# A change to a kernel

A Trainium2 kernel in raw Bass. Each change is traced through the code before it is run; then its result is given, and at the end why.

## The inputs

The reference program's inputs, by name, type and shape:

~~~text
x: float32 [12500, 64]
src: int32 [212500]
dst: int32 [212500]
edge_attr_32: float32 [212500, 32]
edge_type_200: int32 [212500]
L0_gnn_r: float32 [200, 64]
L0_gnn_W: float32 [64, 64]
L1_gnn_W1: float32 [64, 160]
L1_gnn_b1: float32 [64]
L1_gnn_W2: float32 [64, 64]
L1_gnn_b2: float32 [64]
L1_gnn_w_ih: float32 [192, 64]
L1_gnn_w_hh: float32 [192, 64]
L1_gnn_b_ih: float32 [192]
L1_gnn_b_hh: float32 [192]
L2_gnn_W1: float32 [64, 128]
L2_gnn_b1: float32 [128]
L2_gnn_W2: float32 [128, 64]
L2_gnn_b2: float32 [64]
L2_gnn_eps: float32 [1]
L3_gnn_W_l: float32 [64, 64]
L3_gnn_b_l: float32 [64]
L3_gnn_W_r: float32 [64, 64]
~~~

## The kernel

This version passes the check below. Parts that the changes do not touch are left out, as marked.

~~~python
from contextlib import ExitStack
import concourse.bass as bass
from concourse import mybir
ALU = mybir.AluOpType
ACT = mybir.ActivationFunctionType
AX_X = mybir.AxisListType.X
F32 = mybir.dt.float32
BF16 = mybir.dt.bfloat16
I32 = mybir.dt.int32
P = 128
N_NODES = 12500
N_EDGES = 212500
# ... lines 13 to 15 left out
J = 104
# ... lines 17 to 19 left out
GROUPS = J // JG
# ... lines 21 to 23 left out
ST = K * P
SUPERS = -(-N_EDGES // ST)
SUPERS += SUPERS % 2
HALF = SUPERS // 2
# ... lines 28 to 42 left out
PACK = 2 * P
W = 80
ENDS = W + EDGE_F + 1
BASE_MAX = NP - P
EPS = 1e-5
RING = 4
TURNS = SUPERS // RING
LANDED = 16 * K
LAST_TILES = -(-N_EDGES // P) - (SUPERS - 1) * K
WORD = 4
GPS = 8
DSTEP = WORD * GPS
# ... lines 55 to 61 stand in the diff
PIECES = 8
PIECE_ENDS = (0, 12, 24, 36, 48, 60, 72, 85, JU)
HP = 13
RD = 4
UNITS_A = BLOCKS - 1
TURNS_A = 2 * UNITS_A
FIRST_A = TURNS - TURNS_A
TURNS_R = 1
FIRST_STEP = (FIRST_A - TURNS_R) * RING
JQ = 4
assert ENDS <= P and W % 16 == 0 and all((y * (1024 // (W // 16) + 1)) >> 10 == 16 * y // W for y in range(NP // 16))
# ... lines 73 to 79 stand in the diff
    if not (isinstance(value, int) and value <= 0):
        eng.wait_ge(sem, value)
# ... lines 82 to 92 left out
def gnn_kernel(nc, x_in, src_steps, src_rows, dst_rows, src_cols, dst_cols, edge_t, w0bd, w1ab, w1c, w2x, wihx, whx,
               w21, b21, w22, b22, eps_in, wl3, wr3b, out):
    with ExitStack() as ctx:
        def sb(c, name, shape, dt=F32):
            return c.enter_context(nc.sbuf_tensor(name, shape, dt))
        def psum(c, name, shape, dt=F32):
            return c.enter_context(nc.psum_tensor(name, shape, dt))
        def lasting_sem(name):
            return ctx.enter_context(nc.semaphore(name))
        stage_sems = []
        def sem(name):
            stage_sems.append(nc.alloc_semaphore(name=name))
            return stage_sems[-1]
# ... lines 106 to 109 left out
        u_tab = nc.dram_tensor("u_tab", [NP, F], F32).ap()
        dinv_tab = nc.dram_tensor("dinv_tab", [J, P], F32).ap()
        a_tab = nc.dram_tensor("a_tab", [NP, F], F32).ap()
        b_tab = nc.dram_tensor("b_tab", [NP, F], F32).ap()
        h2_tab = nc.dram_tensor("h2_tab", [NP, F], F32).ap()
        h3_tab = nc.dram_tensor("h3_tab", [NP, F], F32).ap()
        sorted_tab = nc.dram_tensor("sorted_tab", [SORTED_ROWS, ROW], F32).ap()
# ... lines 117 to 123 stand in the diff
            return tab[0:NP, :].rearrange("(j p) f -> p j f", p=P)
        x_nm = sb(ctx, "x_nm", [P, J, F])
# ... lines 126 to 135 left out
        ident = sb(ctx, "ident", [P, P])
# ... lines 137 to 154 left out
        def hold(eng, semaphore, value):
            if not (isinstance(value, int) and value <= 0):
                eng.wait_ge(semaphore, value)
                eng.sem_inc(passed, 1)
# ... lines 159 to 167 left out
        class Norm:
# ... lines 169 to 178 left out
            def center(self, dve, c):
                st, cc = self.st, self.chunks[c]
                width = cc.stop - cc.start
# ... lines 182 to 185 left out
            def variance(self, dve, c):
                st, cc = self.st, self.chunks[c]
                dve.wait_ge(squared, self.chunks_before + c + 1)
                width = cc.stop - cc.start
                self.small(dve, dve.tensor_reduce(st[:, 2, cc], self.sq[:, c % 2, 0:width, :], AX_X, ALU.add))
                dve.tensor_scalar(st[:, 3, cc], st[:, 2, cc], 1.0 / F, EPS, ALU.mult, ALU.add).then_inc(var_ready, 1)
            def rescale(self, dve, c):
                st, cc = self.st, self.chunks[c]
                width = cc.stop - cc.start
                dve.wait_ge(rooted, self.chunks_before + c + 1)
                self.small(dve, dve.reciprocal(st[:, 1, cc], st[:, 4, cc]))
                dve.scalar_tensor_tensor(out=h_nm[:, cc, :], in0=h_nm[:, cc, :], scalar=0.0,
                                         in1=st[:, 1, cc, None].to_broadcast([P, width, F]), op0=ALU.max,
                                         op1=ALU.mult).then_inc(normed, 1)
            def square(self, act, c):
                cc = self.chunks[c]
# ... lines 202 to 206 left out
            def root(self, act, c):
                cc = self.chunks[c]
                act.wait_ge(var_ready, self.chunks_before + c + 1)
                nc.scalar.activation(self.st[:, 4, cc], self.st[:, 3, cc], ACT.Sqrt).then_inc(rooted, 1)
            def store(self, sp, table):
                for c, cc in enumerate(self.chunks):
                    sp.wait_ge(normed, self.chunks_before + c + 1)
                    sp.dma_start(by_node(table)[:, cc, :], h_nm[:, cc, :]).then_inc(table_stored, 16)
# ... lines 215 to 220 left out
        with ExitStack() as ph:
# ... lines 222 to 226 left out
            ends = (32, 64, 92, J)
# ... lines 228 to 237 left out
            one_lo = sb(ph, "one_lo", [P, 2, K, P, 2], BF16)
# ... lines 239 to 281 left out
            with nc.Block() as block:
                @block.sync
                def _(sp):
# ... lines 285 to 295 left out
                    for c, end in enumerate(ends):
                        cc = slice(ends[c - 1] if c else 0, end)
# ... lines 298 to 368 left out
                def _(dve):
                    n = 0
                    def step(ins):
                        nonlocal n
                        n += 1
                        ins.then_inc(prep, 1)
# ... lines 375 to 451 left out
                    for c in range(2):
                        half = slice(c * HALF, (c + 1) * HALF)
# ... lines 454 to 547 left out
        with ExitStack() as ph:
# ... lines 549 to 558 left out
            one_lo = sb(ph, "one_lo0", [P, 2, K, P], BF16)
# ... lines 560 to 582 left out
            with nc.Block() as block:
                @block.sync
                def _(sp):
# ... lines 586 to 589 left out
                    def load_windows(r, s):
                        base, more = window_parts_of(s, sp)
# ... lines 592 to 596 left out
                    for i in first_loop_last(sp, TURNS):
                        for r in range(RING):
# ... lines 599 to 602 left out
                            base, more = window_parts_of(s, sp)
# ... lines 604 to 809 left out
                def _(pool):
                    for i in first_loop_last(pool, TURNS):
                        for r in range(RING):
                            s = RING * i + r
                            hold(pool, msg_copied, 2 * s + 2)
                            for k in range(tiles_of(s)):
                                if k % (K // 2) == 0:
                                    hold(pool, at_ready, 2 * s + k // (K // 2) + 1)
                                pool.indirect_dma_start(
                                    sorted_tab[:, :], bass.IndirectOffsetOnAxis(ap=row_at[:, r, k:k + 1], axis=0),
                                    msg[:, r, k, :], None).then_inc(sent[r], 16)
                    for r in range(RING):
                        pool.wait_ge(sent[r], LANDED * TURNS - 16 * (K - LAST_TILES) * (r == RING - 1))
        end_stage()
        early.close()
        with ExitStack() as ph:
# ... lines 826 to 841 left out
            ps_iota = psum(ph, "ps_iota0", [P, 4, P])
# ... lines 843 to 854 left out
            with nc.Block() as block:
                @block.sync
                def _(sp):
                    first_rows = sorted_tab.rearrange("(a s r) f -> a s (r f)", a=1, r=SPAN_ROWS)
                    sp.dma_start(heads[:, 0:SPANS, None], first_rows[:, :, F:ROW], allow_slow_non_contiguous=True).then_inc(heads_in, 16)
                    for i in first_then_loop(sp, SPAN_TURNS):
                        for r in range(RING):
                            s = RING * i + r
                            hold(sp, paired, s - RING + 1)
                            hold(sp, hot_ready[r % 2], 2 * i + r // 2 - 1)
                            hold(sp, sums_past, s - RING + 1)
                            sp.dma_start(landed_rows[:, r, :, :, :].rearrange("p g n f -> p (g n f)"),
                                         sorted_tab[bass.ds(s * SPAN_ROWS, SPAN_ROWS), :]
                                         .rearrange("(p n) f -> p (n f)", p=P)).then_inc(landed[r], 16)
                @block.gpsimd
                def _(pool):
                    for i in first_then_loop(pool, SPAN_TURNS):
                        for r in range(RING):
                            s = RING * i + r
                            b = r % 2
                            hold(pool, seg_main, s - 1)
                            hold(pool, seg_past, s - 1)
                            hold(pool, paired, s + 1)
                            pool.tensor_tensor(shares_of[:, b, :, :], pairs[:, b, :, 0, :], pairs[:, b, :, 1, :],
                                               ALU.add).then_inc(grouped, 1)
                @block.vector
                def _(dve):
# ... lines 882 to 885 left out
                    def accumulate(r, s):
                        b = r % 2
                        base, more = span_parts(s, dve)
# ... lines 889 to 908 left out
                        dve.sem_inc(sums_past, 1)
                    dve.tensor_copy(ps_iota[:, 0, :], iotab[:, :]).then_inc(iota_set, 1)
                    dve.memset(one_row[:, :], 1.0).then_inc(one_set, 1)
                    dve.memset(heads[:, SPANS:SPANS + 1], float(PAD_NODE)).then_inc(tail_set, 1)
# ... lines 913 to 916 left out
                    dve.tensor_tensor(more_r[:, 0, :], heads[:, 1:SPANS + 1], heads[:, 0:SPANS],
                                      ALU.subtract).then_inc(meta_step, 1)
# ... lines 919 to 923 left out
                    dve.scalar_tensor_tensor(out=span_meta[:, :], in0=heads[:, 0:SPANS], scalar=float(PACK2),
                                             in1=head_rows[:, 0, :], op0=ALU.mult, op1=ALU.add).then_inc(meta_step, 1)
# ... lines 926 to 928 left out
                    dve.tensor_tensor(more_r[:, 0, :], head_rows[:, 1, :], head_rows[:, 0, :],
                                      ALU.subtract).then_inc(meta_step, 1)
# ... lines 931 to 971 left out
                def _(pe):
# ... lines 973 to 977 left out
                    def further_products(b, s):
                        base, more = span_parts(s, pe)
# ... lines 980 to 985 left out
                        pe.sem_inc(seg_past, 1)
# ... lines 987 to 1005 left out
        meta_far = sb(ctx, "meta_far", [1, SUPERS], I32)
        cumx_far = sb(ctx, "cumx_far", [1, SUPERS], I32)
# ... lines 1008 to 1021 stand in the diff
            step_n = sb(ph, "step_n", [P, 3, TC])
            step_i = sb(ph, "step_i", [P, TC], I32)
            near = sb(ph, "near", [P, RING, ST], I32)
            near_below = sb(ph, "near_below", [P, 2, ST], BF16)
            start_f = sb(ph, "start_f", [P, TC])
            counts = sb(ph, "counts", [P, THRESHOLDS])
            ends = sb(ph, "plan_ends", [P, 2])
# ... lines 1029 to 1044 stand in the diff
                def _(sp):
                    sp.dma_start(dst_i, dst_rows.rearrange("(c p) e -> p c e", c=2)).then_inc(edges_in, 16)
                    sp.dma_start(src_i, src_rows.rearrange("c p e -> p c e")).then_inc(edges_in, 16)
                    sp.wait_ge(rec_ready, 1)
# ... lines 1049 to 1059 stand in the diff
                              channel_multiplier=WORD * THRESHOLDS).then_inc(limits, 1)
                    pool.wait_ge(near_at, 1)
                    for c in range(TC):
                        if c >= RING:
                            pool.wait_ge(near_counted, c - RING + 1)
# ... lines 1065 to 1072 stand in the diff
                                         stop=True)
                    last.then_inc(ends_turned, 1)
                    pe.wait_ge(flag_ready, 1)
                    pe.matmul(ps_flag[:, 0:2], ones[:, :], flags[:, 4:6], start=True, stop=True).then_inc(flag_spread, 1)
                @block.vector
                def _(dve):
                    n = 0
                    def step(ins):
                        nonlocal n
                        n += 1
                        ins.then_inc(plan, 1)
# ... lines 1084 to 1111 left out
                    dve.sem_inc(rec_ready, 1)
                    for c in range(TC):
                        dve.wait_ge(near_in[c % RING], 16 * (c // RING + 1))
                        dve.tensor_scalar(near_below[:, c % 2, :], near[:, c % RING, :], limit[:, c:c + 1], None,
                                          ALU.is_lt).then_inc(near_counted, 1)
                        dve.wait_ge(near_counted, c + 1)
                        step(dve.tensor_reduce(step_n[:, 2, c:c + 1], near_below[:, c % 2, :], AX_X, ALU.add))
                    settled()
# ... lines 1120 to 1135 stand in the diff
                    settled()
                    for c in range(2):
                        step(dve.tensor_tensor(flags[:, 4 + c:5 + c], flags[:, 1:2], flags[:, 2:3], ALU.mult))
                    settled()
                    dve.sem_inc(flag_ready, 1)
                    step(dve.tensor_scalar(turns_r[:, :], flags[:, 4:6], float(TURNS_R - FIRST_A), float(FIRST_A), ALU.mult,
                                           ALU.add))
                    dve.wait_ge(flag_spread, 1)
# ... lines 1144 to 1163 left out
                    step(dve.scalar_tensor_tensor(out=meta_far[:, :], in0=base_far[0:1, :], scalar=float(PACK),
                                                  in1=rows[:, 2, :], op0=ALU.mult, op1=ALU.add))
                    A, S = FIRST_A * RING, SUPERS
                    step(dve.tensor_tensor_scan(rows[:, 3, A:S], rows[:, 2, A:S], rows[:, 2, A:S], 0.0, ALU.add,
                                                ALU.bypass))
                    settled()
                    step(dve.tensor_tensor_scan(rows[:, 3, 0:A], rows[:, 2, 0:A], rows[:, 2, 0:A], rows[:, 3, S - 1:S],
# ... lines 1171 to 1178 stand in the diff
            LAG = 13
            ends = (7, 15, 22, GROUPS)
            norm = Norm(ph, 1, smalls_before=0 * CHUNKS, bounds=[0] + [e * JG for e in ends])
# ... lines 1182 to 1184 left out
            ps_out = psum(ph, "ps_out", [P, AB, 8, F])
            ps_ht = psum(ph, "ps_ht", [P, AB, 4, P])
# ... lines 1187 to 1193 left out
            with nc.Block() as block:
                @block.sync
                def _(sp):
                    load_first_indices(sp, 1, 0)
                    for g in range(GROUPS):
                        sp.wait_ge(ab_copied, g + 1)
                        for end, tab in enumerate((a_tab, b_tab)):
                            rows_of = tab[g * GN:(g + 1) * GN, :].rearrange("(j p) f -> p j f", p=P)
                            sp.dma_start(rows_of, ab[:, g % 3, end, :, :]).then_inc(ab_out[g % 3], 16)
                    for b in range(3):
                        sp.wait_ge(ab_out[b], 32 * len(range(b, GROUPS, 3)))
                @block.gpsimd
                def _(pool):
                    for g in range(GROUPS):
                        cols = slice(g * JG, (g + 1) * JG)
                        pool.wait_ge(upd_ready, g + 1)
                        pool.tensor_tensor(x_nm[:, cols, :], x_nm[:, cols, :], upd[:, g % 3, :, :],
                                           ALU.add).then_inc(x_updated, 1)
                @block.vector
                def _(dve):
                    for g in range(GROUPS):
# ... lines 1215 to 1217 left out
                        dve.tensor_tensor(upd[:, g % 3, :, :], ps_out[:, g % AB, 0:JG, :],
                                          dinv[:, g * JG:(g + 1) * JG, None].to_broadcast([P, JG, F]),
                                          ALU.mult).then_inc(upd_ready, 1)
# ... lines 1221 to 1267 left out
                def _(act):
                    def keep_h(g):
# ... lines 1270 to 1272 left out
                        nc.scalar.activation(h_t[:, g % AB, :, :], ps_ht[:, g % AB, 0:2, :],
                                             ACT.Copy).then_inc(turned_copied, 1)
                    def keep_ends(g):
# ... lines 1276 to 1278 left out
                        nc.scalar.activation(ab[:, g % 3, :, :, :].rearrange("p e (q c) f -> p q e (c f)", c=2),
                                             ps_ab[:, g % AB, :, :].rearrange("p q (e m) -> p q e m", e=2),
                                             ACT.Copy).then_inc(ab_copied, 1)
# ... lines 1282 to 1295 left out
        def gather_rows(pool, table, dest, landed, used):
            for i in first_loop_last(pool, TURNS):
                for r in range(RING):
# ... lines 1299 to 1301 left out
                    for k in range(tiles_of(s)):
                        pool.indirect_dma_start(
                            dest[:, r, k, :], None, table[:, :],
                            bass.IndirectOffsetOnAxis(ap=idx[:, r, k:k + 1], axis=0)).then_inc(landed[r], 16)
        end_stage()
        with ExitStack() as ph:
# ... lines 1308 to 1315 left out
            hot = sb(ph, "hot1", [P, 2, K, W])
            act_rows = sb(ph, "act_rows", [P, 2, K, F + 1])
# ... lines 1318 to 1329 stand in the diff
            ps_seg = psum(ph, "ps_seg1", [P, 4, P])
            ps_iota = psum(ph, "ps_iota1", [P, 4, P])
# ... lines 1332 to 1340 stand in the diff
            relx_ready, dstx_spread, hotx_ready, prex_done, segx_hot, segx_done = (
                sem(f"l1_{n}") for n in ("relx_ready", "dstx_spread", "hotx_ready", "prex_done", "segx_hot", "segx_done"))
            pre_main, pre_done, pre_added, act_ready, seg_main, acc_done = (
                sem(f"l1_{n}") for n in ("pre_main", "pre_done", "pre_added", "act_ready", "seg_main", "acc_done"))
            with nc.Block() as block:
                @block.sync
                def _(sp):
                    for i in first_then_loop(sp, TURNS):
                        for r in range(RING):
                            s = RING * i + r
                            base, more = window_parts_of(s, sp)
                            if not isinstance(i, int):
                                hold(sp, landed[r], LANDED * i)
                                sp.dma_start(idx[:, r, :], src_steps[bass.ds(s, 1), :, :].rearrange("s p k -> p (s k)")
                                             ).then_inc(idx_in[1][r], 16)
# ... lines 1356 to 1366 stand in the diff
                                    hold(sp, pre_main, s + 1)
                                    hold(sp, prex_done, seen + w + 1)
                                    sp.dma_start(ends_w[0:W, r, :],
                                                 b_tab[bass.ds(further(sp, base, w), W), :]).then_inc(win_x, 16)
                                    hold(sp, win_x, (seen + w + 1) * 16)
# ... lines 1372 to 1379 stand in the diff
                    def one_hots(b, offsets):
# ... lines 1381 to 1393 stand in the diff
                    def relate(b, s):
                        need(dve, dst_spread, s - 1)
                        need(dve, hot_ready, s - 1)
                        dve.tensor_scalar(rel[:, b, :], dstf[:, bass.ds(s * K, K)], base_all[:, bass.ds(s, 1)], -1.0,
                                          ALU.subtract, ALU.max).then_inc(rel_f, 1)
                        dve.wait_ge(rel_f, s + 1)
                        dve.tensor_scalar(relb[:, b, :], rel[:, b, :], float(P), None, ALU.min).then_inc(rel_ready, 1)
                    def accumulate(b, s, base):
                        cols = acc_t[0:F + 1, bass.ds(base, W)]
# ... lines 1403 to 1422 stand in the diff
                        with dve.If(more > 0):
# ... lines 1424 to 1427 left out
                            with dve.Fori(0, more) as w:
                                hold(dve, segx_done, seen + w + 1)
                                dve.tensor_scalar(relx[:, :], relx[:, :], -float(W), None, ALU.add)
# ... lines 1431 to 1437 left out
                    for i in first_loop_last(dve, TURNS):
                        for r in range(RING):
# ... lines 1440 to 1444 left out
                            dve.tensor_scalar(ends_of[0:W, r, :, :], ps_dst[0:W, :, :], pidx[0:W, 0:1], None,
                                              ALU.is_equal).then_inc(hot_t_ready, 1)
# ... lines 1447 to 1454 stand in the diff
                                if not (isinstance(s, int) and s == 0):
                                    further_sums(1 - b, s - 1)
                                own_more = dve.value_load(meta[0:1, bass.ds(s, 1)], min_val=0,
                                                          max_val=BASE_MAX * PACK + PACK - 1) % PACK
                                with dve.If(own_more > 0):
# ... lines 1460 to 1462 left out
                                    with dve.Fori(0, own_more) as w:
# ... lines 1464 to 1466 left out
                                        dve.tensor_scalar(relxb[:, :], relx[:, :], -1.0, float(P), ALU.max,
# ... lines 1468 to 1471 left out
                                        dve.tensor_scalar(ends_of[0:W, r, :, :], ps_dst[0:W, :, :], pidx[0:W, 0:1], None,
                                                          ALU.is_equal).then_inc(hotx_ready, 1)
# ... lines 1474 to 1480 stand in the diff
                            dve.tensor_tensor(pre[:, b, :, :], ps_pre[:, b, :, :], a_rows[:, r, :, :],
                                              ALU.add).then_inc(pre_added, 1)
                    base, more = window_parts_of(SUPERS - 1, dve)
                    accumulate(1, SUPERS - 1, base)
                    further_sums(1, SUPERS - 1)
                @block.tensor
                def _(pe):
# ... lines 1488 to 1502 left out
                    def further_sums(b, s):
                        base, more = window_parts_of(s, pe)
# ... lines 1505 to 1512 left out
                    def groups(b, s, low, high):
                        for k in range(low, high):
# ... lines 1515 to 1519 left out
                            pe.matmul(ps_adj[:, k % 2, 0:KEYS], one_lo[:, b, k, :], one_key[:, b, k, :], start=True,
                                      stop=True).then_inc(adj_done, 1)
                    pe.wait_ge(edge_w_in, 16 * RING)
                    for started in (dstx_spread, prex_done, segx_done):
                        pe.sem_inc(started, 1)
# ... lines 1525 to 1574 left out
                def _(act):
# ... lines 1576 to 1578 left out
                    def keep(b, s, stored, low, high):
                        for k in range(low, high):
# ... lines 1581 to 1583 left out
                            nc.scalar.activation(adj[:, b, :, k * WORD:(k + 1) * WORD],
                                                 ps_adj[:, k % 2, 0:KEYS].rearrange("p (j d) -> p j d", d=WORD),
                                                 ACT.Copy).then_inc(adj_kept, 1)
# ... lines 1587 to 1611 left out
        with ExitStack() as ph:
            GBUF = 3
            HBUF = 2
            ends = (8, 16, 23, GROUPS)
# ... lines 1616 to 1632 left out
                def _(sp):
                    load_first_indices(sp, 2, FIRST_A * RING)
                    sp.dma_start(cnt_tab.rearrange("(a j) p -> a (j p)", a=1), acc_t[F:F + 1, :]).then_inc(cnt_out, 16)
                    sp.wait_ge(cnt_out, 16)
                    sp.dma_start(cnt_j[:, :], cnt_tab).then_inc(cnt_back, 16)
                    sp.wait_ge(cnt_back, 16)
                    norm.store(sp, h2_tab)
# ... lines 1640 to 1703 left out
                def _(pool):
                    for g in range(GROUPS):
                        cols = slice(g * JG, (g + 1) * JG)
                        b = g % GBUF
                        pool.wait_ge(n_ready, g + 1)
                        if g >= GBUF:
                            pool.wait_ge(x_done, g - GBUF + 1)
                        pool.tensor_tensor(mix[:, b, :, :], h_nm[:, cols, :], new[:, b, :, :], ALU.subtract).then_inc(d1, 1)
                        pool.wait_ge(d1, g + 1)
                        pool.tensor_tensor(mix[:, b, :, :], mix[:, b, :, :], rz[:, b, :, F:2 * F], ALU.mult).then_inc(d2, 1)
                        pool.wait_ge(d2, g + 1)
                        pool.tensor_tensor(mix[:, b, :, :], mix[:, b, :, :], new[:, b, :, :], ALU.add).then_inc(d3, 1)
# ... lines 1716 to 1753 left out
        def edge_sums(layer, table):
            with ExitStack() as ph:
# ... lines 1756 to 1765 left out
                ps_iota = psum(ph, f"ps_iota{layer}", [P, 4, P])
# ... lines 1767 to 1806 left out
                with nc.Block() as block:
                    @block.sync
                    def _(sp):
                        sp.dma_start(by_node(x_tab), x_nm[:, :, :]).then_inc(x_saved, 16)
                        def load_indices(r, t, s):
                            hold(sp, landed[r], LANDED * t)
                            sp.dma_start(idx[:, r, :], src_steps[bass.ds(s, 1), :, :].rearrange("s p k -> p (s k)")
                                         ).then_inc(idx_in[layer][r], 16)
                        with sp.Fori(1, TURNS_A) as i:
                            for r in range(RING):
                                load_indices(r, i, FIRST_A * RING + RING * i + r)
                        for i, steps in rest(sp):
                            for r in range(RING):
                                load_indices(r, TURNS_A + i, steps[r])
# ... lines 1821 to 1837 left out
                    def _(dve):
# ... lines 1839 to 1862 left out
                        def accumulate(q, s, b):
                            base, more = far_parts(s, dve)
# ... lines 1865 to 1981 left out
                    def _(pe):
# ... lines 1983 to 2011 left out
                        def products(q, s, r, t, b):
                            word = pe.value_load(meta_far[0:1, bass.ds(s, 1)], min_val=0,
                                                 max_val=BASE_MAX * PACK + PACK - 1)
# ... lines 2015 to 2054 left out
        with ExitStack() as ph:
            HB = 3
            ends = (8, 16, 23, GROUPS)
# ... lines 2058 to 2084 left out
                def _(act):
                    for g in range(GROUPS):
                        act.wait_ge(hid_done, g + 1)
                        if g >= HB:
                            act.wait_ge(out_ready, g - HB + 1)
                        nc.scalar.activation(hid[:, g % HB, :], ps_hid[:, g % HB, :], ACT.Relu,
                                             bias=b21_sb[:, 0:1]).then_inc(hid_ready, 1)
                        for c, end in enumerate(ends[:-1]):
                            if g == end + 2:
                                norm.square(act, c)
                            if g == end + 4:
                                norm.root(act, c)
                    norm.square(act, CHUNKS - 1)
                    norm.root(act, CHUNKS - 2)
                    norm.root(act, CHUNKS - 1)
# ... lines 2100 to 2120 left out
                def _(sp):
                    load_first_indices(sp, 3, FIRST_A * RING)
                    norm.store(sp, h3_tab)
# ... lines 2124 to 2126 left out
        with ExitStack() as ph:
            GB = 8
            NG = J // GB
            LIN = 3
            ends = (4, 8, 11, NG)
# ... lines 2132 to 2135 left out
            with nc.Block() as block:
                @block.tensor
                def _(pe):
                    for g in range(NG):
                        if g >= 4:
                            pe.wait_ge(meaned, g - 3)
                        for q in range(GB):
                            j = g * GB + q
                            last = pe.matmul(ps_l[:, g % 4, q, :], acc_t[:, j * P:(j + 1) * P], wl3_sb[:, :],
                                             start=True, stop=True)
                        last.then_inc(l_done, 1)
# ... lines 2147 to 2164 left out
                def _(pool):
                    for g in range(NG):
                        cols = slice(g * GB, (g + 1) * GB)
                        pool.wait_ge(meaned, g + 1)
                        pool.tensor_tensor(lin[:, g % LIN, :, :], lin[:, g % LIN, :, :], h_nm[:, cols, :],
                                           ALU.add).then_inc(summed, 1)
                @block.sync
                def _(sp):
                    first = 0
                    for end in ends:
                        cc = slice(first * GB, end * GB)
                        sp.wait_ge(x_done, end)
                        sp.dma_start(by_node(out)[:, cc, :], x_nm[:, cc, :]).then_inc(stored, 16)
                        first = end
                    sp.wait_ge(stored, 16 * len(ends))
# ... lines 2180 to 2246 left out
~~~

## The check

Each version is built for the chip and then run in the instruction-level simulator with its race detector on. The run must end, and the outputs must be finite and agree with the reference within bounds. A version can fail by a data race, a semaphore race, a deadlock, NaN or inf, wrong values, a read of memory that it has not written, or a refusal by the build. The simulator fills memory that was never written with NaN and refuses most reads of bytes that still belong to an earlier tile. The race detector takes semaphore waits and drains, with what follows from them, as order. Queue order serves between TensorE's matmuls and transposes, except in the row-tile case below; on another engine it does not order a compute instruction's write after an earlier compute instruction's read, whatever the distance. It also counts as data races, when nothing orders them, two engines on one PSUM bank and 32-partition quadrant, reads included; two matmuls from different row tiles of one tiling mode into one bank and quadrant; and two Pool instructions in which different Q7 cores both read or both write the same 16 partitions, the cores being counted from each operand's start partition. A wait on an engine's compute instruction covers its earlier compute instructions. Most reads of SBUF or PSUM bytes last written under another tensor's name are refused, padding included.

## Change 1, to the kernel above

~~~diff
--- before.py
+++ after.py
@@ -55,7 +55,11 @@
 KEYS = JU * WORD
 CODE = 512
 DENSE = SUPERS * DSTEP
-THRESHOLDS = DENSE // WORD // P
+NODE_GROUPS = DENSE // WORD
+THRESHOLDS = -(-NODE_GROUPS // P)
+BATCH = 4
+BATCHES = -(-THRESHOLDS // BATCH)
+END_ROW, END_COL = divmod(NODE_GROUPS, THRESHOLDS) if NODE_GROUPS < P * THRESHOLDS else (P - 1, THRESHOLDS)
 DCOLS = 512
 DCHUNKS = DCOLS // DSTEP
 BLOCKS = DENSE // DCOLS
@@ -73,7 +77,7 @@
 assert SORTED_ROWS % (FILLS * P) == 0 and FILL_ROWS * ROW <= NP - 3 * ST and SUPERS * F == NP and SORTED_ROWS < 1 << 24
 assert SPAN_GROUPS * SPANS * SHARE >= EP + (SHARE - 1) * JU * P and JU * P <= NP
 assert SUPERS % RING == 0 and SPANS % RING == 0 and 0 < LAST_TILES <= K
-assert KEYS <= CODE and THRESHOLDS * P * WORD == DENSE and BLOCKS * DCOLS == DENSE and FIRST_A * RING <= P
+assert KEYS <= CODE and END_ROW < P and BLOCKS * DCOLS == DENSE and GPS % 2 == 0 and FIRST_A * RING <= P
 assert 2 * PIECES == 4 * RING and TURNS_A * JQ < JU <= (TURNS_A + 1) * JQ and (TURNS_A + 1) * JQ <= J
 assert GROUPS % 2 == 0 and J % CHUNKS == 0 and PAD_NODE + P <= NP <= PACK * W and HALF <= P
 def need(eng, sem, value):
@@ -117,7 +121,6 @@
         lo_tab = nc.dram_tensor("lo_tab", [SUPERS + 1, ST], BF16).ap()
         cnt_tab = nc.dram_tensor("cnt_tab", [J, P], F32).ap()
         rec_tab = nc.dram_tensor("rec_tab", [EP, 2], F32).ap()
-        starts_tab = nc.dram_tensor("starts_tab", [P, THRESHOLDS], F32).ap()
         x_tab = nc.dram_tensor("x_tab", [NP, F], F32).ap()
         adj_tab = nc.dram_tensor("adj_tab", [SUPERS, P, JU * DSTEP], BF16).ap()
         def by_node(tab):
@@ -1008,14 +1011,17 @@
         is_dense = sb(ctx, "is_dense", [P, 2])
         turns_r = sb(ctx, "turns_r", [1, 2], I32)
         until_dense = ExitStack()
-        starts = sb(until_dense, "starts", [1, P * THRESHOLDS], I32)
+        key_all = sb(until_dense, "key_all", [P, P, THRESHOLDS])
+        lo_all = sb(until_dense, "lo_all", [P, P, THRESHOLDS], BF16)
         with ExitStack() as ph:
             TC = THRESHOLDS + 1
             edges = h_nm[0:HALF, :, :].rearrange("p j f -> p (j f)").bitcast(I32)
             src_i, dst_i, part_i = (edges[:, n * 2 * ST:(n + 1) * 2 * ST].rearrange("p (c e) -> p c e", c=2)
                                     for n in range(3))
             low_i = sb(ph, "low_i", [HALF, 2, ST], I32)
-            rec = sb(ph, "rec_rows", [HALF, 2, ST, 2])
+            rec_run = sb(ph, "rec_run", [P, max(4 * ST, THRESHOLDS * 2 * P)])
+            rec = rec_run[0:HALF, 0:4 * ST].rearrange("p (c e a) -> p c e a", c=2, a=2)
+            run = rec_run[:, 0:THRESHOLDS * 2 * P].rearrange("p (c e a) -> p c e a", e=P, a=2)
             limit_i = sb(ph, "limit_i", [P, TC], I32)
             limit = sb(ph, "limit", [P, TC])
             below = sb(ph, "below", [P, TC, SUPERS])
@@ -1029,16 +1035,21 @@
             flags = sb(ph, "flags", [1, 8])
             ones = sb(ph, "plan_ones", [1, P])
             first_dense = sb(ph, "first_dense", [P, 2])
-            start_row = sb(ph, "start_row", [1, P * THRESHOLDS])
+            start_i = sb(ph, "start_i", [P, THRESHOLDS], I32)
+            run_part = sb(ph, "run_part", [P, 2, 2, BATCH, P])
             rows = sb(ph, "plan_rows", [1, 8, SUPERS])
-            rows_int = sb(ph, "plan_rows_int", [1, 6, SUPERS], I32)
+            rows_int = below[0:1, 0:6, :].bitcast(I32)
             ps_ends = psum(ph, "ps_ends", [P, 512])
             ps_flag = psum(ph, "ps_flag", [P, 512])
+            ps_run = psum(ph, "ps_run", [P, 2, 2, BATCH, P])
             edges_in, rec_ready, rec_out, limits, near_at, near_counted, plan = (
                 sem(f"p_{n}") for n in ("edges_in", "rec_ready", "rec_out", "limits", "near_at", "near_counted", "plan"))
-            starts_ready, starts_out, starts_in, ends_ready, ends_turned, flag_ready, flag_spread = (
-                sem(f"p_{n}") for n in ("starts_ready", "starts_out", "starts_in", "ends_ready", "ends_turned",
-                                        "flag_ready", "flag_spread"))
+            starts_ready, ends_ready, ends_turned, flag_ready, flag_spread = (
+                sem(f"p_{n}") for n in ("starts_ready", "ends_ready", "ends_turned", "flag_ready", "flag_spread"))
+            keys_split, lo_split, run_turned, keys_kept, lo_kept = (
+                sem(f"p_{n}") for n in ("keys_split", "lo_split", "run_turned", "keys_kept", "lo_kept"))
+            run_in = [sem(f"p_run_in{n}") for n in range(BATCHES)]
+            batches = [slice(n * BATCH, min(n * BATCH + BATCH, THRESHOLDS)) for n in range(BATCHES)]
             near_in = [sem(f"p_near_in{b}") for b in range(RING)]
             with nc.Block() as block:
                 @block.sync
@@ -1049,11 +1060,6 @@
                     by_row = rec_tab.rearrange("(c p e) a -> c p (e a)", c=2, p=HALF)
                     for c in range(2):
                         sp.dma_start(by_row[c], rec[:, c, :, :].rearrange("p e a -> p (e a)")).then_inc(rec_out, 16)
-                    sp.wait_ge(starts_ready, 1)
-                    sp.dma_start(starts_tab, start_f[:, 0:THRESHOLDS]).then_inc(starts_out, 16)
-                    sp.wait_ge(starts_out, 16)
-                    sp.dma_start(start_row[:, :], starts_tab.rearrange("(a p) t -> a (p t)", a=1)).then_inc(starts_in, 16)
-                    sp.wait_ge(rec_out, 32)
                 @block.gpsimd
                 def _(pool):
                     pool.iota(limit_i[:, :], [[WORD, TC]], base=0,
@@ -1065,8 +1071,43 @@
                         pool.indirect_dma_start(near[:, c % RING, :], None, dst_rows[:, :],
                                                 bass.IndirectOffsetOnAxis(ap=step_i[:, c:c + 1], axis=0)
                                                 ).then_inc(near_in[c % RING], 16)
+                    pool.wait_ge(rec_out, 32)
+                    pool.wait_ge(starts_ready, 1)
+                    for c in range(THRESHOLDS):
+                        pool.indirect_dma_start(run[:, c, :, :].rearrange("p e a -> p (e a)"), None, rec_tab[:, :],
+                                                bass.IndirectOffsetOnAxis(ap=start_i[:, c:c + 1], axis=0)
+                                                ).then_inc(run_in[c // BATCH], 16)
+                @block.scalar
+                def _(act):
+                    for n, cc in enumerate(batches):
+                        width = cc.stop - cc.start
+                        act.wait_ge(run_in[n], 16 * width)
+                        if n >= 2:
+                            act.wait_ge(run_turned, n - 1)
+                        nc.scalar.activation(run_part[:, n % 2, 1, 0:width, :], run[:, cc, :, 1], ACT.Copy).then_inc(lo_split, 1)
+                        if n >= 1:
+                            cc = batches[n - 1]
+                            act.wait_ge(run_turned, n)
+                            nc.scalar.activation(lo_all[:, :, cc].rearrange("e p c -> e c p"),
+                                                 ps_run[:, (n - 1) % 2, 1, 0:cc.stop - cc.start, :],
+                                                 ACT.Copy).then_inc(lo_kept, 1)
+                    cc = batches[-1]
+                    act.wait_ge(run_turned, BATCHES)
+                    nc.scalar.activation(lo_all[:, :, cc].rearrange("e p c -> e c p"),
+                                         ps_run[:, (BATCHES - 1) % 2, 1, 0:cc.stop - cc.start, :],
+                                         ACT.Copy).then_inc(lo_kept, 1)
                 @block.tensor
                 def _(pe):
+                    for n, cc in enumerate(batches):
+                        pe.wait_ge(keys_split, n + 1)
+                        pe.wait_ge(lo_split, n + 1)
+                        if n >= 2:
+                            pe.wait_ge(keys_kept, n - 1)
+                            pe.wait_ge(lo_kept, n - 1)
+                        for a in range(2):
+                            for c in range(cc.stop - cc.start):
+                                last = pe.transpose(ps_run[:, n % 2, a, c, :], run_part[:, n % 2, a, c, :], ident[:, :])
+                        last.then_inc(run_turned, 1)
                     pe.wait_ge(ends_ready, 1)
                     for c in range(2):
                         last = pe.matmul(ps_ends[0:1, c * P:(c + 1) * P], ends[:, c:c + 1], ident[:, :], start=True,
@@ -1120,16 +1161,33 @@
                     step(dve.scalar_tensor_tensor(out=start_f[:, :], in0=step_n[:, 1, :], scalar=float(ST),
                                                   in1=step_n[:, 2, :], op0=ALU.mult, op1=ALU.add))
                     settled()
-                    dve.sem_inc(starts_ready, 1)
+                    dve.tensor_copy(start_i[:, :], start_f[:, 0:THRESHOLDS]).then_inc(starts_ready, 1)
                     step(dve.tensor_tensor(counts[:, :], start_f[:, 1:TC], start_f[:, 0:THRESHOLDS], ALU.subtract))
-                    step(dve.tensor_copy(ends[:, 1:2], start_f[:, THRESHOLDS:TC]))
+                    step(dve.tensor_copy(ends[:, 1:2], start_f[:, END_COL:END_COL + 1]))
                     settled()
                     step(dve.tensor_reduce(ends[:, 0:1], counts[:, :], AX_X, ALU.max))
                     settled()
                     dve.sem_inc(ends_ready, 1)
+                    def keep_keys(n):
+                        cc = batches[n]
+                        dve.wait_ge(run_turned, n + 1)
+                        dve.tensor_copy(key_all[:, :, cc].rearrange("e p c -> e c p"),
+                                        ps_run[:, n % 2, 0, 0:cc.stop - cc.start, :]).then_inc(keys_kept, 1)
+                    for n, cc in enumerate(batches):
+                        width = cc.stop - cc.start
+                        dve.wait_ge(run_in[n], 16 * width)
+                        if n >= 2:
+                            dve.wait_ge(run_turned, n - 1)
+                        dve.scalar_tensor_tensor(out=run_part[:, n % 2, 0, 0:width, :],
+                                                 in0=limit[:, cc, None].to_broadcast([P, width, P]),
+                                                 scalar=-float(CODE // WORD), in1=run[:, cc, :, 0], op0=ALU.mult,
+                                                 op1=ALU.add).then_inc(keys_split, 1)
+                        if n >= 1:
+                            keep_keys(n - 1)
+                    keep_keys(BATCHES - 1)
                     dve.wait_ge(ends_turned, 1)
                     step(dve.tensor_reduce(flags[:, 0:1], ps_ends[0:1, 0:P], AX_X, ALU.max))
-                    step(dve.tensor_scalar(flags[:, 2:3], ps_ends[0:1, 2 * P - 1:2 * P], float(FIRST_STEP * ST), None,
+                    step(dve.tensor_scalar(flags[:, 2:3], ps_ends[0:1, P + END_ROW:P + END_ROW + 1], float(FIRST_STEP * ST), None,
                                            ALU.is_ge))
                     settled()
                     step(dve.tensor_scalar(flags[:, 1:2], flags[:, 0:1], float(P), None, ALU.is_le))
@@ -1171,8 +1229,6 @@
                                                 ALU.add, ALU.bypass))
                     settled()
                     step(dve.tensor_tensor(cumx_far[:, :], rows[:, 3, :], rows[:, 2, :], ALU.subtract))
-                    dve.wait_ge(starts_in, 16)
-                    step(dve.tensor_copy(starts[:, :], start_row[:, :]))
         end_stage()
         with ExitStack() as ph:
             AB = 2
@@ -1318,12 +1374,8 @@
             ps_dst = psum(ph, "ps_dst1", [P, K, P])
             ps_pre = psum(ph, "ps_pre", [P, 2, K, F])
             keys_i = sb(ph, "keys_i", [P, KEYS], I32)
-            steps_i = sb(ph, "steps_i", [P, SUPERS], I32)
-            group_i = sb(ph, "group_i", [P, GPS], I32)
-            step_code = sb(ph, "step_code", [P, SUPERS])
-            group_code = sb(ph, "group_code", [P, GPS])
-            rec = sb(ph, "rec", [P, RING, GPS, 2])
-            key_of = sb(ph, "key_of", [P, 2, GPS])
+            keys = key_all[:, :, :].rearrange("e p c -> e (p c)")
+            lows = lo_all[:, :, :].rearrange("e p c -> e (p c)")
             one_lo = sb(ph, "one_lo1", [P, 2, GPS, P], BF16)
             one_key = sb(ph, "one_key", [P, 2, GPS, KEYS], BF16)
             adj = sb(ph, "adj", [P, 2, JU, DSTEP], BF16)
@@ -1332,9 +1384,9 @@
             ps_adj = psum(ph, "ps_adj", [P, 2, 4 * P])
             win_in, edge_in, landed = ([sem(f"l1_{n}{r}") for r in range(RING)] for n in ("win_in", "edge_in", "landed"))
             edge_w_in = sem("l1_edge_w_in")
-            rec_in, adj_out = [sem(f"l1_rec_in{r}") for r in range(RING)], [sem(f"l1_adj_out{b}") for b in range(2)]
-            counters, codes_set, keyed, lo_hot, key_hot, adj_done, adj_kept = (
-                sem(f"l1_{n}") for n in ("counters", "codes_set", "keyed", "lo_hot", "key_hot", "adj_done", "adj_kept"))
+            adj_out = [sem(f"l1_adj_out{b}") for b in range(2)]
+            counters, lo_hot, key_hot, adj_done, adj_kept = (
+                sem(f"l1_{n}") for n in ("counters", "lo_hot", "key_hot", "adj_done", "adj_kept"))
             iota_set, cleared, ones_ready, win_x, rel_f, rel_ready, dst_spread, hot_t_ready, hot_ready = (
                 sem(f"l1_{n}") for n in ("iota_set", "cleared", "ones_ready", "win_x", "rel_f", "rel_ready", "dst_spread",
                                          "hot_t_ready", "hot_ready"))
@@ -1356,11 +1408,6 @@
                             hold(sp, pre_done, s - RING + 1)
                             sp.dma_start(ends_of[W:ENDS, r, :, :].rearrange("p k e -> p (k e)"), edge_t[:, bass.ds(s * ST, ST)]).then_inc(edge_in[r], 16)
                             sp.dma_start(ends_w[0:W, r, :], b_tab[bass.ds(base, W), :]).then_inc(win_in[r], 16)
-                            hold(sp, lo_hot, s - RING + 1)
-                            hold(sp, keyed, s - RING + 1)
-                            for k in range(GPS):
-                                at = sp.value_load(starts[0:1, bass.ds(s * GPS + k, 1)], min_val=0, max_val=N_EDGES)
-                                sp.dma_start(rec[:, r, k, :], rec_tab[bass.ds(at, P), :]).then_inc(rec_in[r], 16)
                             with sp.If(more > 0):
                                 seen = before(sp, s)
                                 with sp.Fori(0, more) as w:
@@ -1372,8 +1419,6 @@
                 @block.gpsimd
                 def _(pool):
                     pool.iota(keys_i[:, :], [[1, KEYS]], base=0, channel_multiplier=0).then_inc(counters, 1)
-                    pool.iota(steps_i[:, :], [[CODE * GPS, SUPERS]], base=0, channel_multiplier=0).then_inc(counters, 1)
-                    pool.iota(group_i[:, :], [[CODE, GPS]], base=0, channel_multiplier=0).then_inc(counters, 1)
                     gather_rows(pool, a_tab, a_rows, landed, pre_added)
                 @block.vector
                 def _(dve):
@@ -1381,13 +1426,10 @@
                         return dve.tensor_tensor(hot[:, b, :, :], ps_iota[:, 0:1, 0:W].to_broadcast([P, K, W]),
                                                  offsets[:, :, None].to_broadcast([P, K, W]), ALU.is_equal)
                     key_row = ps_iota[:, :, :].rearrange("p a b -> p (a b)")[:, None, 0:KEYS]
-                    dve.wait_ge(counters, 3)
+                    dve.wait_ge(counters, 1)
                     dve.tensor_copy(key_row[:, 0, :], keys_i[:, :]).then_inc(iota_set, 1)
-                    dve.tensor_copy(step_code[:, :], steps_i[:, :]).then_inc(codes_set, 1)
-                    dve.tensor_copy(group_code[:, :], group_i[:, :]).then_inc(codes_set, 1)
                     dve.memset(acc_t[0:F, :], 0.0).then_inc(cleared, 1)
                     dve.memset(acc_t[F:F + 2, :], 1.0).then_inc(cleared, 1)
-                    dve.wait_ge(codes_set, 2)
                     dve.memset(act_rows[:, :, :, :], 1.0).then_inc(ones_ready, 1)
                     dve.wait_ge(iota_set, 1)
                     dve.wait_ge(cleared, 2)
@@ -1403,20 +1445,16 @@
                         need(dve, acc_done, s)
                         dve.wait_ge(seg_main, s + 1)
                         dve.tensor_tensor(cols, cols, ps_seg[0:F + 1, 0, 0:W], ALU.add).then_inc(acc_done, 1)
-                    def group_keys(i, r):
-                        s, b = RING * i + r, r % 2
-                        dve.wait_ge(rec_in[r], 16 * GPS * i + 16 * GPS)
+                    def group_rows(s, r):
                         hold(dve, adj_done, GPS * (s - 1))
-                        dve.scalar_tensor_tensor(out=key_of[:, b, :], in0=rec[:, r, :, 0],
-                                                 scalar=step_code[:, bass.ds(s, 1)], in1=group_code[:, :],
-                                                 op0=ALU.subtract, op1=ALU.subtract).then_inc(keyed, 1)
-                        dve.tensor_tensor(one_lo[:, b, :, :], ps_iota[:, 0:1, :].to_broadcast([P, GPS, P]),
-                                          rec[:, r, :, 1:2].to_broadcast([P, GPS, P]), ALU.is_equal).then_inc(lo_hot, 1)
-                        dve.wait_ge(keyed, s + 1)
-                    def group_columns(i, r, h):
-                        b, half = r % 2, slice(h * (GPS // 2), (h + 1) * (GPS // 2))
-                        dve.tensor_tensor(one_key[:, b, half, :], key_row.to_broadcast([P, GPS // 2, KEYS]),
-                                          key_of[:, b, half, None].to_broadcast([P, GPS // 2, KEYS]),
+                        dve.tensor_tensor(one_lo[:, r % 2, :, :], ps_iota[:, 0:1, :].to_broadcast([P, GPS, P]),
+                                          lows[:, bass.ds(s * GPS, GPS), None].to_broadcast([P, GPS, P]),
+                                          ALU.is_equal).then_inc(lo_hot, 1)
+                    def group_columns(s, r, h):
+                        half = GPS // 2
+                        dve.tensor_tensor(one_key[:, r % 2, h * half:h * half + half, :],
+                                          key_row.to_broadcast([P, half, KEYS]),
+                                          keys[:, bass.ds(s * GPS + h * half, half), None].to_broadcast([P, half, KEYS]),
                                           ALU.is_equal).then_inc(key_hot, 1)
                     def further_sums(b, s):
                         base, more = window_parts_of(s, dve)
@@ -1447,8 +1485,8 @@
                             need(dve, pre_done, s)
                             dve.wait_ge(rel_f, s + 1)
                             one_hots(b, rel[:, b, :]).then_inc(hot_ready, 1)
-                            group_keys(i, r)
-                            group_columns(i, r, 0)
+                            group_rows(s, r)
+                            group_columns(s, r, 0)
                             if not (isinstance(s, int) and s == 0):
                                 accumulate(1 - b, s - 1, last_base)
                             with dve.If(more > 0):
@@ -1474,7 +1512,7 @@
                                         dve.drain()
                                 dve.drain()
                             relate(1 - b, s + 1)
-                            group_columns(i, r, 1)
+                            group_columns(s, r, 1)
                             need(dve, act_ready, s - 1)
                             hold(dve, pre_done, s + 1)
                             dve.wait_ge(landed[r], LANDED * i + 16 * tiles_of(s))
~~~

### Trace

1. Hunks in order.
   - Constants: THRESHOLDS becomes a ceiling; BATCH, BATCHES, END_ROW and END_COL are new; the assert changes.
   - `starts_tab` goes.
   - `starts` is replaced by `key_all` and `lo_all`. `rec` and `run` share `rec_run`. `start_row` goes; `start_i`, `run_part` and PSUM `ps_run` come; `rows_int` moves onto `below`.
   - Semaphores: `starts_out` and `starts_in` go; `keys_split`, `lo_split`, `run_turned`, `keys_kept`, `lo_kept` and four `run_in` come.
   - SP drops the starts round trip and its wait on `rec_out`. Pool gathers `run`. ACT gets a split and keep program, PE gets transposes, DVE gets splits and `keep_keys`.
   - Layer 1: `rec`, `key_of` and the code tables go, as do `rec_in`, `codes_set` and `keyed`; `group_rows` and `group_columns` read `lows` and `keys`.

2. Constants. K = 8 and ST = 1024 give ceil(212500/1024) = 208 = SUPERS. With J = 104, NP = 13312 = 208*64, which fits the assert. DENSE = 208*32 = 6656, NODE_GROUPS = 1664, THRESHOLDS = 13, the same as before. 1664 < 128*13 is false, so END_ROW = 127 and END_COL = 13. `start_f[:, 13:14]` is the old `THRESHOLDS:TC`, and column P+127 is the old 2P-1. The batches are 0:4, 4:8, 8:12 and 12:13.

3. `rec_run`: does the gather overwrite `rec` while SP still reads it? Width is max(4096, 3328) = 4096 floats, and both views carry one tensor name. Pool executes `pool.wait_ge(rec_out, 32)`, and 32 is the whole sum of the two stores, so both the reads of `rec` and the writes of `rec_tab` have landed. The Trainium skill's page on DMA says only the full completion count means the data landed; the wait takes exactly that. `start_i` arrives through `starts_ready`, attached to the producing copy, which follows `settled()`.

4. Gather extent. Each index takes 256 contiguous floats from a table with rows of 2, as overlapping windows. The other gathers printed use whole rows. The Trainium skill does not say whether the builder derives the length from the destination; by the destination shape it reads 128 records from `start`. The highest start is 212500, and 212500+128 is below EP = 212992, so the access stays in bounds. All 128 partitions of `run` are written. This remains the least certain operand, but no printed line contradicts it.

5. Key arithmetic. `limit` is 4*(13p+c), so `limit * -128` is -512*(13p+c), i.e. minus CODE times the group. The old subtraction was CODE*GPS*s + CODE*k, the same for group 8s+k. Products stay under 851968, exact in fp32. After the transpose, `ps_run[e, ., ., c, p]` goes to `key_all[e, p, c]`; flattened, index 13p+c is the group, so `keys[:, 8s:8s+8]` is right, ending at 1664 for s = 207. The low part is compared with 0 to 127; such integers are exact in bf16. Records of neighbouring groups get keys below 0 or at least 512 and match no column, as before.

6. Transposes. `ident` and `run_part` are F32, and so is `ps_run`. Each (parity, a) slice is 4*128*4 = 2048 bytes, one bank; `ps_ends` and `ps_flag` take two more, six in all. Does the second transpose in a bank disturb the first? `first_mm` clears bits, not data, per the Trainium skill's PSUM page, and nothing accumulates here, so the four columns survive.

7. Bank sharing. PE on batch n writes parity n%2 after `keys_kept` and `lo_kept` >= n-1, so batch n-2 has been read out of both banks. For n = 2 the waits are for 1; for n = 3, for 2. DVE reads a = 0 and ACT reads a = 1, in different banks. `keep_keys(n-1)` waits `run_turned` >= n, and ACT does too. No two engines meet in one bank.

8. `run_part` reuse. DVE and ACT write slot n%2 at n >= 2 after `run_turned` >= n-1, so the transposes of n-2 are complete. PE takes both halves through `keys_split` and `lo_split` >= n+1. The `run_in` waits are 64, 64, 64 and 16, the whole sum of each group's DMAs, so no partial count can satisfy one.

9. Deadlock question: PE now transposes before waiting `ends_ready`. DVE splits 0, splits 1, keeps 0, splits 2, keeps 1, splits 3, keeps 2, keeps 3. ACT does the same. PE batch 2 needs keep 0, which follows no wait on batch 2. PE then reaches `ends_ready`, already raised; DVE waits `ends_turned` only after the last keep. Pool's gathers need SP's stores and DVE's starts, both upstream. The chain has no cycle.

10. `rows_int` on `below`: six of 14 rows, partition 0, same dtype size. The uses of both are largely in left-out lines. The printed `step`/`settled()` pairs after `start_f`, which depends on the counts, order the later DVE writes after those reads. Nothing printed contradicts it.

11. Space. In the plan stage, bytes per partition: key_all replaces starts at 6656; +3328 lo_all, +8192 run_part, +52 start_i, -6656 start_row, -4992 rows_int: net -76. Layer 1 grows 3328-2048 = 1280. The update stage grows 3328. The totals cannot be formed from the printed lines.

12. Layer 1 removals. `group_rows` keeps `hold(dve, adj_done, GPS * (s - 1))`, which frees slot r%2 of `one_lo` and `one_key` from step s-2; at s = 2 it asks 8. Did the lost `keyed` wait order anything else? `relate` has its own `hot_ready`, `dst_spread` and `rel_f` waits, `accumulate` has `acc_done`, and `pre` has `act_ready` and `pre_done`. SP's lost holds protected only `rec`; `hold(sp, pre_done, s - RING + 1)` still stands for the rest. `counters` now reaches 1 and is awaited at 1. `key_all` and `lo_all` were written in an earlier block under those names.

13. Operands. `one_lo` and `one_key` take one PSUM input and one SBUF input on DVE, within the one-PSUM-input rule. Dynamic slices with a trailing broadcast axis keep steps inside a partition. ACT's bf16 output goes to SBUF, so the narrow PSUM write rule does not apply.

14. Weighing. No race, cycle or wrong index came out. The riskiest access is the overlapping gather into bytes that held `rec`; `pool.wait_ge(rec_out, 32)` closes its order, and the bound 212628 < 212992 closes its extent. What remains is a builder refusal of the window gather, or space in stages that cannot be summed. The forecast is a pass.

Verdict before the run: it passes the check (chance of passing: 72 in 100).

### Result

The version failed with a data race.

~~~text
RaceCondition: Single-core race (core 0)
READ(flags) without proper synchronization with prior op WRITE(flags) which is DVE instruction #4596, but this READ is only synchronized with DVE instructions through #4593.
Prior Instruction I-8709 : DVE TensorReduce wait:S[p_ends_turned]>=1 out=[dt.float32@flags_set:[[8, 1], [1, 1]]] in=[dt.float32@ps_ends_set:[[512, 1], [1, 128]]] op=AluOpType.max axis=AxisListType.X  update:S[p_plan]++1
Current Instruction I-8712 : DVE TensorScalarPtr wait:S[p_plan]>=5 out=[dt.float32@flags_set+1:[[8, 1], [1, 1]]] in=[dt.float32@flags_set:[[8, 1], [1, 1]], 128] op0=AluOpType.is_le reverse0=False op1=AluOpType.bypass reverse1=False apply_transpose=False is_tensor_scalar_addr=False is_scalar_tensor_tensor=False is_tensor_tensor_scan=False negate_second_output=False  update:S[p_plan]++1
~~~

## Trying a fix

The message says that the `TensorScalarPtr` reading `flags[:, 0:1]` waits only for `p_plan` >= 5, while the `TensorReduce` that wrote it, DVE #4596, is ordered only through #4593. The number 5 is far too low: the `near_below` loop alone makes 14 counted steps. `step` counts in the `n` of `_(dve)` by `nonlocal n`, and the added `for n, cc in enumerate(batches):` rebinds that same `n`. With four batches it leaves 3; the two `flags` steps make it 5, and `settled()` (its body is left out, likely a wait for `n`) then waits for a count long passed. Every later `settled()` is too low as well. The counter must survive the loop, so the DVE loop variable is renamed. `keep_keys(n)` has its own parameter; the ACT and PE loops count nothing.

~~~diff
--- before.py
+++ after.py
@@ -1174,15 +1174,15 @@
                         dve.tensor_copy(key_all[:, :, cc].rearrange("e p c -> e c p"),
                                         ps_run[:, n % 2, 0, 0:cc.stop - cc.start, :]).then_inc(keys_kept, 1)
-                    for n, cc in enumerate(batches):
+                    for m, cc in enumerate(batches):
                         width = cc.stop - cc.start
-                        dve.wait_ge(run_in[n], 16 * width)
-                        if n >= 2:
-                            dve.wait_ge(run_turned, n - 1)
-                        dve.scalar_tensor_tensor(out=run_part[:, n % 2, 0, 0:width, :],
+                        dve.wait_ge(run_in[m], 16 * width)
+                        if m >= 2:
+                            dve.wait_ge(run_turned, m - 1)
+                        dve.scalar_tensor_tensor(out=run_part[:, m % 2, 0, 0:width, :],
                                                  in0=limit[:, cc, None].to_broadcast([P, width, P]),
                                                  scalar=-float(CODE // WORD), in1=run[:, cc, :, 0], op0=ALU.mult,
                                                  op1=ALU.add).then_inc(keys_split, 1)
-                        if n >= 1:
-                            keep_keys(n - 1)
+                        if m >= 1:
+                            keep_keys(m - 1)
                     keep_keys(BATCHES - 1)
                     dve.wait_ge(ends_turned, 1)
~~~

With `m` in the loop, `n` keeps the true number of steps, so the `settled()` before the `is_le` read waits for the reduce, and all later ones regain their order, including those that guard `rows` and `rows_int`. No semaphore is added, and no tensor or byte of space changes. The risk is a second fault hidden so far, in left-out uses of `rows_int` or in the layer 1 block, where the `keyed` wait is gone. A pass is likely. Chance of passing: 85 in 100.

The patched version passed the check.

The pass confirms the cause: with `m` in the DVE loop, the reported pair and every later access in the run are ordered. The patch cures the fault, adds no wait beyond those the counter was meant to give, and gives up nothing of the change. That `settled()` waits for `n`, and that later ones guard `rows` and `rows_int`, rested on left-out lines. The patched version was not run on a chip.

## Why change 1 failed

Python scope decides: a loop target is an assignment to the function's own name. Before the change no printed loop rebound it.

By the Trainium skill's VectorE page, one intervening instruction removed measured staleness, as for the reported pair. But the multiply reads `flags[:, 1:2]` straight after its write, the case that page warns of, and `dve.sem_inc(flag_ready, 1)` is no longer held until the multiplies have completed. Harm on a chip is likely; not run.

The trace in hindsight. Step 10's conclusion stands as far as the lines are printed: the `settled()` calls between `start_f` and the batch loop still use a true count. It did not set apart the pairs after that loop. Steps 8 and 9 ran the DVE batch loop by hand, yet never set its header beside `n = 0` and `nonlocal n` in the same function.

So step 14's "No race, cycle or wrong index came out" is false as to the race. Its two remaining doubts, the window gather and the space, are settled by the pass of the patched version, which keeps both as they were. Step 3's use of `settled()` holds, since it precedes the rebinding. The byte sums of step 11, the bank count of step 6 and the batch waits of steps 7 and 8 recount correctly.

To carry over. When a change adds a loop or assignment inside a function that keeps a semaphore count in a Python variable, check that no new name rebinds that counter, and recompute the next wait's value after the loop.
